# A change to a kernel

A Trainium2 kernel in raw Bass. Each change is traced through the code before it is run; then its result is given, and at the end why.

## The inputs

The reference program's inputs, by name, type and shape:

~~~text
L0_attn_x: float32 [32, 256, 128]
L0_attn_Wq: float32 [128, 128]
L0_attn_bq: float32 [128]
L0_attn_Wk: float32 [128, 128]
L0_attn_bk: float32 [128]
L0_attn_Wv: float32 [128, 128]
L0_attn_bv: float32 [128]
L0_attn_Wo: float32 [128, 128]
L0_attn_bo: float32 [128]
L0_attn_g: float32 [16]
L0_attn_Wg1: float32 [64, 128]
L0_attn_bg1: float32 [64]
L0_attn_Wg2: float32 [16, 64]
L0_attn_bg2: float32 [16]
L0_ffn_gate_w: float32 [128, 4]
L0_ffn_gate_b: float32 [4]
L0_ffn_dp_w1: float32 [128, 64]
L0_ffn_dp_b1: float32 [64]
L0_ffn_dp_w2: float32 [64, 1]
L0_ffn_dp_b2: float32 [1]
L0_ffn_ew1: float32 [4, 128, 256]
L0_ffn_eb1: float32 [4, 256]
L0_ffn_ew2: float32 [4, 256, 128]
L0_ffn_eb2: float32 [4, 128]
L0_c: float32 [32, 128]
L0_wmod: float32 [128, 768]
L1_attn_Wq: float32 [128, 128]
L1_attn_Wkv: float32 [128, 256]
L1_attn_Wo: float32 [128, 128]
L1_ffn_Wg: float32 [128, 8]
L1_ffn_bg: float32 [8]
L1_ffn_W1: float32 [8, 128, 512]
L1_ffn_b1: float32 [8, 512]
L1_ffn_W2: float32 [8, 512, 128]
L1_ffn_b2: float32 [8, 128]
L1_c: float32 [32, 128]
L1_wmod: float32 [128, 768]
~~~

## The kernel

This version passes the check below. Parts that the changes do not touch are left out, as marked.

~~~python
from contextlib import ExitStack
import concourse.bass as bass
from concourse import mybir
F32 = mybir.dt.float32
F16 = mybir.dt.float16
BF16 = mybir.dt.bfloat16
I32 = mybir.dt.int32
ALU = mybir.AluOpType
ACT = mybir.ActivationFunctionType
AX = mybir.AxisListType
B, T, D = 32, 256, 128
P = 128
TT = T // P
NT = B * TT
H, DH = 16, 8
HG = 4
# ... lines 17 to 41 left out
def program(nc, a, out):
    ctx = ExitStack()
    with ctx:
# ... lines 45 to 50 left out
        x_sb = sb("x_sb", [P, NT, D])
        hTr = sb("hT", [P, NT * RW])
        hT = hTr[:, 0:NT * P]
# ... lines 54 to 74 left out
        logit = [sb("logit0", [P, NT, E0]), sb("logit1", [P, NT, E1])]
        blank = shared[:, 2 * NJ * T:2 * NJ * T + 4 * RW].rearrange("p (n c) -> p n c", c=RW)
        comb3 = [sb("comb3_0", [P, NT, 3, E0], BF16)]
# ... lines 78 to 83 left out
        toki = sb("toki", [P, NT], I32)
# ... lines 85 to 87 left out
        slot = sb("slot", [P, NT, 2], I32)
# ... lines 89 to 106 left out
        zdp = sb("zdp", [P, NT, 1])
# ... lines 108 to 111 left out
        identb = sb("identb", [P, P], BF16)
        ones = sb("ones", [P, 1])
        spare = sb("spare", [P, CH])
        maskQ = sb("maskQ", [P, P], BF16)
# ... lines 116 to 124 left out
        stats = sb("stats", [P, NT, 6])
        mean = sb("mean", [P, NT])
        rstd = sb("rstd", [P, NT])
        away = sb("away", [P, NT])
        dev = sb("dev", [P, NT])
        var = sb("var", [P, NT])
# ... lines 131 to 134 left out
        rt = sb("rt", [P, NT, E0])
        rank = sb("rank", [P, NT, E0])
        rt1 = rt[:].rearrange("p n e -> p (n e)")[:, 0:QN * E1].rearrange("p (n e) -> p n e", e=E1)
        rank1 = rank[:].rearrange("p n e -> p (n e)")[:, 0:QN * E1].rearrange("p (n e) -> p n e", e=E1)
        rm = sb("rm", [P, NT, 1])
        kt = sb("kt", [P, NT, 1])
# ... lines 141 to 154 left out
        mx = sb("mx", [P, TT, NJ, HG])
# ... lines 156 to 183 left out
        OP = pb("OP", [P, 2, 512])
        M = pb("M", [P, 2, 512])
        bank = [SP[0][:, 0, :], SP[0][:, 1, :], SP[1][:, 0, :], SP[1][:, 1, :],
                OP[:, 0, :], OP[:, 1, :], M[:, 0, :], M[:, 1, :]]
        g_dram = [nc.dram_tensor(f"g_dram{n}", (B, D), F32, kind="Internal").ap() for n in range(4)]
        gate_dram = nc.dram_tensor("gate_dram", (HG, B, NJ), F32, kind="Internal").ap()
# ... lines 190 to 196 left out
        row_out, row_in, gate_out, gate_in = sem("row_out"), sem("row_in"), sem("gate_out"), sem("gate_in")
# ... lines 198 to 202 left out
        def sems(kind, n, names):
            return {k: sem(f"{kind}{n}_{k}") for k in names.split()}
        norm_s = [sems("norm", 0, "stat z zT h x gelu"),
                  sems("norm", 1, "gelu rexp wload0 wload1 whi wlo")]
        att_s = [sems("att", 0, "proj qkv sq guess rn scaled hi lo turned0 turned1 turned2 vs score exp pv o aT wo wr x var stat z zT h low lg xin"),
                 sems("att", 1, "init stat z2 z2T ha proj raw hi lo vs turned0 turned1 turned2 again0 again1 again2 mfill mred mrow score exp sel pv o aT wo wr x "
# ... lines 209 to 225 left out
        CHUNKS = 4
        CHOSEN = [b1_ + 5 for _, b1_ in PARTS_B]
        def part_of(n):
            q = [b0 <= n < b1_ for b0, b1_ in PARTS_B].index(True)
            return q, n - PARTS_B[q][0]
        def sent_rows(q):
            return 16 * 2 * TT * sum(b1_ - b0 for b0, b1_ in PARTS_B[q % 2:q + 1:2])
        def z3_at(n):
# ... lines 234 to 240 stand in the diff
                return (shared[:] if c < 2 else ksT[:].rearrange("p a j t -> p (a j t)").bitcast(F32))[:, at:at + COLS[0] // 2]
            return free[:, (c % 2) * COLS[l] // 2:(c % 2 + 1) * COLS[l] // 2]
        def weight_part(l, c, part):
            return w16[l][:, c // 2, part, (c % 2) * COLS[l] // 2:(c % 2 + 1) * COLS[l] // 2]
        @block.sync
        def _(sp):
            def weights(l):
                s = norm_s[1]
                for c in range(CHUNKS):
                    if l and c >= 2:
                        sp.wait_ge(s["wlo"], CHUNKS * l + c - 1)
                    sp.dma_start(stage(l, c), a[f"w{c // 2 + 1}_{l}"][:, (c % 2) * COLS[l] // 2:(c % 2 + 1) * COLS[l] // 2]
# ... lines 253 to 258 left out
            for i in range(8):
                sp.dma_start(x_sb[:, i * 8:i * 8 + 8, :], xd[:, i * 8:i * 8 + 8, :]).then_inc(x_in[i], 16)
# ... lines 261 to 264 left out
            def spread(n):
                sp.wait_ge(row_out, 64)
                sp.dma_start(rows[:].rearrange("p b d -> p (b d)"),
                             g_dram[n].rearrange("b d -> (b d)").partition_broadcast(P)).then_inc(row_in, 16)
            spread(0)
            sp.wait_ge(gl_fin, 1)
            sp.dma_start(gate_dram.rearrange("g b j -> b g j"), gs[:].rearrange("b (g j) -> b g j", g=HG)).then_inc(gate_out, 16)
            sp.wait_ge(gate_out, 16)
            for g in range(HG):
                sp.dma_start(gateG[32 * g:32 * g + 32].rearrange("p b j -> p (b j)"),
                             gate_dram[g].rearrange("b j -> (b j)").partition_broadcast(32)).then_inc(gate_in, 16)
# ... lines 276 to 290 left out
            for e in range(E1):
                n = HROWS // BLK // E1
                sp.dma_start(hd[:, n * e:n * e + n, :], blank.rearrange("p n c -> p (n c)").unsqueeze(1).to_broadcast([P, n, 4 * RW])
# ... lines 294 to 306 left out
            def turn_again(b):
                for part, pieces in enumerate((((0, 0, NJ), (1, 0, NJ // 2)), ((1, NJ // 2, NJ),))):
# ... lines 309 to 311 left out
                    for t, j0, j1 in pieces:
                        sp.dma_start(qs3[b % 3][:, j0:j1, t * P:(t + 1) * P],
                                     st2[b % 2][:, 0, t * H + HG * j0:t * H + HG * j1].rearrange("p h f d -> p (h f d)"),
# ... lines 315 to 342 left out
            for c in range(NT // 4):
# ... lines 344 to 347 left out
                if c >= 3:
                    sp.wait_ge(k["done"], c - 2)
                    sp.dma_start(od[:, 4 * (c - 3):4 * (c - 2), :], x_sb[:, 4 * (c - 3):4 * (c - 2), :]).then_inc(y_out, 16)
            for c in range(NT // 4 - 3, NT // 4):
                sp.wait_ge(k["done"], c + 1)
                sp.dma_start(od[:, 4 * c:4 * c + 4, :], x_sb[:, 4 * c:4 * c + 4, :]).then_inc(y_out, 16)
            sp.wait_ge(y_out, 16 * NT // 4)
            phase(sp, 5)
        @block.gpsimd
        def _(pool):
            one_s = ones[:, 0:1].to_broadcast([P, T])
            def weight_low(c):
                s = norm_s[1]
                pool.wait_ge(s["whi"], c + 1)
                pool.tensor_tensor(weight_part(0, c, 1), stage(0, c), weight_part(0, c, 0),
                                   ALU.subtract).then_inc(s["wlo"], 1)
            pool.memset(ident[:], 0.0)
            pool.memset(maskQ[:], 0.0)
# ... lines 366 to 369 left out
            pool.affine_select(out=maskQ[:], in_=maskQ[:], compare_op=ALU.is_ge, fill=NEG,
# ... lines 371 to 373 left out
            pool.tensor_copy(identb[:], ident[:])
# ... lines 375 to 382 left out
            pool.iota(toki[:], pattern=[[1, NT]], base=0, channel_multiplier=NT)
# ... lines 384 to 405 left out
            def causal():
# ... lines 407 to 417 left out
                def low(b):
                    pool.wait_ge(s["hi"], b + 1)
                    heads = qkv[:, 0:2].rearrange("p w t (h d) -> p w (t h) d", d=DH)
                    pool.tensor_tensor(st2[b % 2][:, 0, :, 1, :], heads[:, 0], st2[b % 2][:, 0, :, 0, :], ALU.subtract)
                    pool.tensor_tensor(st2[b % 2][:, 1, :, 2, :], heads[:, 1], st2[b % 2][:, 1, :, 0, :],
                                       ALU.subtract).then_inc(s["lo"], 1)
                def place_v(b):
                    if b >= 3:
                        pool.wait_ge(s["pv"], CH * (b - 2))
                    pool.tensor_tensor(vs3[b % 3][:, :, :, 0:DH].rearrange("p t h d -> p (t h) d"),
                                       qkv[:, 2].rearrange("p t (h d) -> p (t h) d", d=DH),
                                       one_s[:, 0:T].rearrange("p (n d) -> p n d", d=DH), ALU.mult).then_inc(s["vs"], 1)
# ... lines 430 to 436 left out
                for b in range(2):
                    low(b)
                    place_v(b)
                q = n = 0
                for b in range(B):
                    for u in range(CH):
                        select(b, u)
                        if u == 1 and b + 2 < B:
                            low(b + 2)
                            place_v(b + 2)
# ... lines 447 to 456 left out
            def spread_y():
# ... lines 458 to 464 left out
                for c in range(NT // 4):
                    pool.wait_ge(k[f"yin{c % 4}"], 32 * (c // 4 + 1))
                    pool.tensor_tensor(yb[:, c % 4, 0], yb[:, c % 4, 0], yb[:, c % 4, 1], ALU.add).then_inc(k["sum"], 1)
            def dense():
# ... lines 469 to 482 left out
                def lengths(b):
                    pool.wait_ge(s["guess"], b + 1)
                    newton(rn[:, b % 2], n2[:, b % 2], nt[:]).then_inc(s["rn"], 1)
                def place_v(b):
                    pool.wait_ge(s["qkv"], b + 1)
                    if b >= 3:
                        pool.wait_ge(s["pv"], CH * (b - 2))
                    pool.tensor_tensor(vsd[b % 3][:, :, :, 0:DH].rearrange("p t h d -> p (t h) d"),
                                       qkvd[b % 2][:, 2].rearrange("p t (h d) -> p (t h) d", d=DH),
                                       one_s[:, 0:T].rearrange("p (n d) -> p n d", d=DH), ALU.mult).then_inc(s["vs"], 1)
                def deviation(c):
                    at = slice(2 * TT * c, 2 * TT * c + 2 * TT)
                    pool.wait_ge(s["var"], c + 1)
                    newton(rstd[:, at], var[:, at], dev[:, at])
                    pool.drain()
                    pool.tensor_tensor(away[:, at], mean[:, at], rstd[:, at], ALU.mult).then_inc(s["stat"], 1)
# ... lines 499 to 507 stand in the diff
                        deviation((b - 3) // 2)
                    if b + 2 < B:
                        place_v(b + 2)
                    if b >= 4:
# ... lines 512 to 519 stand in the diff
                    low(n)
            def experts(l, E):
                s = exp_s[l]
                def one(g, par):
                    for e in range(1, E):
# ... lines 525 to 541 left out
        def _(act):
# ... lines 543 to 548 left out
            def weight_high(l, c):
                s = norm_s[1]
                act.wait_ge(s[f"wload{c % 2}"], 32 + (16 * (c // 2 + 1) if l else 0))
                act.activation(weight_part(l, c, 0), stage(l, c), ACT.Copy, scale=WSCALE)
                act.drain()
                act.activation(stage(l, c), stage(l, c), ACT.Copy, scale=WSCALE).then_inc(s["whi"], 1)
            def norm(b):
                s = norm_s[0]
                act.wait_ge(s["zT"], b + 1)
                act.activation(hT[:, b * T:(b + 1) * T], bank[b % 2][:, 0:T], ACT.Identity,
                               bias=modT[0][:, SA, b:b + 1], scale=modT[0][:, CA, b:b + 1]).then_inc(s["h"], 1)
            def gate(b):
                s = norm_s[0]
                act.wait_ge(s["x"], b + 1)
# ... lines 563 to 580 stand in the diff
                    act.wait_ge(s["qkv"], b + 1)
                    if b:
                        act.wait_ge(s["guess"], b)
                    act.activation(sq[:], qkvd[b % 2][:, 0:2], ACT.Square).then_inc(s["sq"], 1)
                def high(b):
                    act.wait_ge(s["scaled"], b + 1)
                    if b >= 2:
                        act.wait_ge(s[f"turned{(b - 2) % 3}"], 64 * ((b - 2) // 3 + 1))
                    heads = qkvd[b % 2][:, 0:2].rearrange("p w t (h d) -> p w (t h) d", d=DH)
                    wide = [P, TT * H, 2, DH]
                    act.activation(std[b % 2][:, 0, :, 0:3:2, :], heads[:, 0].unsqueeze(2).to_broadcast(wide), ACT.Copy)
                    act.activation(std[b % 2][:, 1, :, 0:2, :], heads[:, 1].unsqueeze(2).to_broadcast(wide),
                                   ACT.Copy).then_inc(s["hi"], 1)
# ... lines 594 to 599 left out
                def normal(n):
                    act.wait_ge(s["stat"], n // 2 + 1)
                    if n:
                        act.wait_ge(s["zT"], n)
                    for t in range(TT):
                        k = TT * n + t
                        last = act.activation(z[:, 0, t, :], x_sb[:, k, :], ACT.Identity, bias=away[:, k:k + 1],
                                              scale=rstd[:, k:k + 1])
                    last.then_inc(s["z"], 1)
                def enter(n):
                    act.wait_ge(s["zT"], n + 1)
                    if n >= 2:
                        act.wait_ge(s["lg"], n - 1)
                        act.wait_ge(s["low"], n - 1)
                    for dst in (h16[:, 0, n], hcur[:, n % 2, :]):
# ... lines 615 to 630 stand in the diff
                    exp(b, 2)
                    if b + 2 < B:
                        high(b + 2)
                    exp(b, 3)
                    exp(b, 4)
                    if b + 3 < B:
                        square(b + 3)
                    if b >= 3:
                        normal(b - 3)
                    exp(b, 5)
                    exp(b, 6)
# ... lines 642 to 647 stand in the diff
            def router():
                s = norm_s[1]
                act.wait_ge(s["rexp"], 1)
                act.activation(rt[:], rt[:], ACT.Exp).then_inc(s["gelu"], 1)
            def causal():
                s, r = att_s[1], rt_s
                def scaled(dst, tile):
                    return act.activation(dst, x_sb[:, tile, :], ACT.Identity, bias=away[:, tile:tile + 1],
                                          scale=rstd[:, tile:tile + 1])
# ... lines 657 to 676 left out
                def high(b):
                    act.drain()
                    if b >= 2:
                        act.wait_ge(s[f"again{(b - 2) % 3}"], 48 * ((b - 2) // 3 + 1))
                    heads = qkv[:, 0:2].rearrange("p w t (h d) -> p w (t h) d", d=DH)
                    wide = [P, TT * H, 2, DH]
                    act.activation(st2[b % 2][:, 0, :, 0:3:2, :], heads[:, 0].unsqueeze(2).to_broadcast(wide), ACT.Copy)
                    act.activation(st2[b % 2][:, 1, :, 0:2, :], heads[:, 1].unsqueeze(2).to_broadcast(wide),
                                   ACT.Copy).then_inc(s["hi"], 1)
# ... lines 686 to 716 left out
                act.wait_ge(s["stat"], 1)
# ... lines 718 to 721 left out
                for b in range(2):
                    raw(b)
                    high(b)
                z2(2)
                enter(2)
                for b in range(B):
                    exp(b, 0)
                    if b + 2 < B:
                        raw(b + 2)
                        high(b + 2)
                    if b - 1 in CHOSEN:
                        route_exp(CHOSEN.index(b - 1))
# ... lines 734 to 749 left out
                for n in range(B - 5, B + 1):
# ... lines 751 to 756 left out
                    if B - 4 <= n < B:
                        weight_high(1, n - (B - 4))
# ... lines 759 to 814 left out
        def _(dve):
            def first_stats(chunks):
                for i in chunks:
                    dve.wait_ge(x_in[i], 16)
                    for k in range(8):
                        dve.bn_stats(stats[:, 8 * i + k, :], x_sb[:, 8 * i + k, :])
# ... lines 821 to 825 left out
            def rsqrt(y, x, t):
                guess(y, x)
                for _ in range(3):
# ... lines 829 to 835 left out
            def statistics(at=slice(0, NT)):
                m, d, v, raw = mean[:, at], dev[:, at], var[:, at], stats[:, at, :]
                dve.tensor_tensor(m, raw[:, :, 1], raw[:, :, 4], ALU.add)
                dve.tensor_tensor(d, raw[:, :, 1], raw[:, :, 4], ALU.subtract)
                dve.tensor_tensor(v, raw[:, :, 2], raw[:, :, 5], ALU.add)
                dve.drain()
                dve.tensor_scalar(m, m, 0.5, None, ALU.mult)
                dve.tensor_tensor(d, d, d, ALU.mult)
                dve.tensor_scalar(v, v, 1.0 / D, LN_EPS, ALU.mult, ALU.add)
                dve.drain()
                dve.scalar_tensor_tensor(v, d, 0.25, v, ALU.mult, ALU.add)
                dve.drain()
                rsqrt(rstd[:, at], v, d)
            def tile_stats(k, tiles):
                for t in range(tiles):
                    dve.bn_stats(stats[:, k + t, :], x_sb[:, k + t, :])
# ... lines 852 to 869 left out
            def gains():
                dve.wait_ge(g_mm, 1)
                for l in range(2):
                    dve.tensor_copy(graw[:, 2 * l:2 * l + 2, :].rearrange("p n d -> p (n d)"), bank[4 + l][0:B, 2 * D:4 * D])
                dve.drain()
                flat = [v.rearrange("p n d -> p (n d)") for v in (graw, gsign, gmag)]
                dve.tensor_scalar(flat[1], flat[0], 0.0, 2.0, ALU.is_ge, ALU.mult)
                dve.scalar_tensor_tensor(flat[2], flat[0], -1.0, flat[0], ALU.mult, ALU.max)
                dve.drain()
                dve.tensor_scalar(flat[2], flat[2], 0.25, None, ALU.max)
                dve.drain()
                dve.scalar_tensor_tensor(flat[0], flat[1], -1.0, flat[2], ALU.add, ALU.mult).then_inc(g_fin, 1)
            def blanks():
                dve.wait_ge(rt_s["blank"], 1)
                dve.tensor_copy(bidf[:], bidx[:])
                dve.memset(blank[:, :, D:D + 1], float(B * T))
                dve.memset(blank[:, :, D + 3:D + 4], -1.0)
                for g in range(NBLK):
                    dve.tensor_scalar(offg[:, g, :], offi[:], float(g * BLK), None, ALU.add)
                dve.memset(seen[:], 0.0)
                dve.drain().then_inc(rt_s["blank"], 1)
            def bias_rows():
                dve.wait_ge(w_in, 16 * len(LOADS))
                b2w = oT[0:2].rearrange("p j t -> p (j t)")
                dve.tensor_scalar(b2w, b2w, WSCALE, None, ALU.mult)
                dve.drain()
# ... lines 896 to 910 stand in the diff
                dve.wait_ge(gl_exp, 1)
                dve.tensor_scalar(gl[:], gl[:], 1.0, None, ALU.add)
                dve.drain()
                dve.scalar_tensor_tensor(gs[:], gs[:], 1.0, gl[:], ALU.add, ALU.mult)
# ... lines 915 to 929 stand in the diff
                s = att_s[0]
                def take(b):
                    if b >= 2:
                        dve.wait_ge(s["vs"], b - 1)
                    for t in range(TT):
                        dve.wait_ge(s["proj"], TT * b + t + 1)
                        last = dve.tensor_tensor(qkvd[b % 2][:, :, t, :], M[:, t, 0:3 * D].rearrange("p (w d) -> p w d", w=3),
                                                 bqkv[:].rearrange("p (w d) -> p w d", w=3), ALU.add)
                    last.then_inc(s["qkv"], 1)
                def lengths(b):
                    x, y = n2[:, b % 2], rn[:, b % 2]
                    dve.wait_ge(s["sq"], b + 1)
                    dve.tensor_reduce(x.unsqueeze(2), sq[:].rearrange("p w t (h d) -> p (w t h) d", d=DH), AX.X, ALU.add)
                    dve.drain()
                    dve.tensor_scalar(x, x, NORM_EPS ** 2, None, ALU.max)
                    dve.drain()
                    guess(y, x).then_inc(s["guess"], 1)
                def unit(b):
                    heads = qkvd[b % 2][:, 0:2].rearrange("p w t (h d) -> p (w t h) d", d=DH)
                    dve.wait_ge(s["rn"], b + 1)
                    dve.tensor_tensor(heads, heads, rn[:, b % 2].unsqueeze(2).to_broadcast([P, 2 * TT * H, DH]),
                                      ALU.mult).then_inc(s["scaled"], 1)
                def low(b):
                    dve.wait_ge(s["hi"], b + 1)
                    heads = qkvd[b % 2][:, 0:2].rearrange("p w t (h d) -> p w (t h) d", d=DH)
                    wide = [P, TT * H, 2, DH]
                    for w, dst in enumerate((std[b % 2][:, 0, :, 1:4:2, :], std[b % 2][:, 1, :, 2:4, :])):
                        last = dve.tensor_tensor(dst, heads[:, w].unsqueeze(2).to_broadcast(wide),
                                                 std[b % 2][:, w, :, 0:1, :].to_broadcast(wide), ALU.subtract)
                    last.then_inc(s["lo"], 1)
                def tail_t(b, i):
                    dve.wait_ge(s["pv"], CH * b + 4 * i + 4)
                    dve.transpose(oT[:, 2 * i:2 * i + 2, :].rearrange("p j t -> p (j t)"), OP[:, i, :]).then_inc(s["o"], 1)
                def tail_n(b):
# ... lines 964 to 966 left out
                    dve.tensor_tensor(r4, r4, gateG[:, b, :].unsqueeze(2).unsqueeze(3).to_broadcast([P, NJ, T // 32, 1]), ALU.mult)
                    dve.drain()
                    dve.tensor_tensor(an[:].rearrange("p (s j) d -> p j s d", j=NJ), o4[:, :, :, 0:DH],
                                      r4.to_broadcast([P, NJ, T // 32, DH]), ALU.mult)
                    dve.drain()
                    dve.transpose(aT[:], an[:].rearrange("p n d -> p (n d)")).then_inc(s["aT"], 1)
                def tail_w(b):
                    dve.wait_ge(s["wo"], b + 1)
                    w = OP[:, 1, T:T + TT * D].rearrange("p (t d) -> p t d", t=TT)
                    dve.tensor_tensor(ao[:], w, bo[:].unsqueeze(1).to_broadcast([P, TT, D]), ALU.add).then_inc(s["wr"], 1)
                def tail_g(b):
                    dve.drain()
                    dve.tensor_tensor(ao[:], ao[:], rows[:, b:b + 1, :].to_broadcast([P, TT, D]), ALU.mult)
                def tail_x(b):
                    dve.drain()
                    xs = x_sb[:, TT * b:TT * b + TT, :]
                    dve.tensor_tensor(xs, xs, ao[:], ALU.add).then_inc(s["x"], 1)
                def variance(c):
                    at = slice(2 * TT * c, 2 * TT * c + 2 * TT)
# ... lines 986 to 991 left out
                    dve.tensor_scalar(mean[:, at], mv[:, :, 0], -1.0, None, ALU.mult)
                    dve.drain()
                    guess(rstd[:, at], v).then_inc(s["var"], 1)
                def extra(n):
                    nx, par = NX[1], n % 2
                    dve.wait_ge(s["lg"], n + 1)
                    dve.tensor_tensor(xt[:, par], M[:, 1, 0:TT * nx].rearrange("p (t x) -> p t x", t=TT),
                                      bx[1][:].unsqueeze(1).to_broadcast([P, TT, nx]), ALU.add).then_inc(s["xin"], 1)
                def depth(n):
                    nx, par = NX[1], n % 2
                    dve.drain()
                    dve.tensor_copy(logit[0][:, TT * n:TT * n + TT, :], xt[:, par, :, 0:E0])
# ... lines 1004 to 1029 stand in the diff
                    if b + 2 < B:
                        unit(b + 2)
                    if b + 3 < B:
                        take(b + 3)
                    if b:
                        tail_w(b - 1)
                    if b + 2 < B:
                        low(b + 2)
                    if b:
                        tail_g(b - 1)
                    if b + 3 < B:
                        lengths(b + 3)
# ... lines 1042 to 1057 left out
                tile_stats(NT - TT, TT)
# ... lines 1059 to 1062 left out
            def causal():
                s, r = att_s[1], rt_s
                dve.drain()
                statistics()
                dve.scalar_tensor_tensor(away[:], mean[:], -1.0, rstd[:], ALU.mult, ALU.mult)
                dve.drain().then_inc(s["stat"], 1)
# ... lines 1069 to 1074 left out
                def max_row(b, part):
                    at = (slice(0, 3 * H // 2), slice(3 * H // 2, 2 * H))[part]
                    dve.drain()
                    dve.wait_ge(s[f"turned{b % 3}"], 64 * (b // 3 + 1))
                    dve.tensor_scalar(st2[b % 2][:, 0, at, 3, 0:1], mx[:].rearrange("p t j g -> p (t j g)")[:, at].unsqueeze(2),
                                      -1.0 / MSHIFT, None, ALU.mult).then_inc(s["mrow"], 1)
                def tail_t(b, i):
                    dve.wait_ge(s["pv"], CH * b + 4 * i + 4)
                    dve.transpose(oT[:, 2 * i:2 * i + 2, :].rearrange("p j t -> p (j t)"), OP[:, i, :]).then_inc(s["o"], 1)
# ... lines 1084 to 1087 left out
                def tail_n(b, j):
                    dve.tensor_tensor(an[:].rearrange("p (s j) d -> p j s d", j=NJ)[:, 2 * j:2 * j + 2],
                                      o4[:, 2 * j:2 * j + 2, :, 0:DH],
                                      r4[:, 2 * j:2 * j + 2].to_broadcast([P, 2, T // 32, DH]), ALU.mult)
# ... lines 1092 to 1094 left out
                def tail_w(b):
                    dve.wait_ge(s["wo"], b + 1)
                    w = OP[:, 1, T:T + TT * D].rearrange("p (t d) -> p t d", t=TT)
                    dve.tensor_tensor(ao[:], w, rows[:, b:b + 1, :].to_broadcast([P, TT, D]), ALU.mult).then_inc(s["wr"], 1)
                def tail_x(b):
                    dve.drain()
                    xs = x_sb[:, TT * b:TT * b + TT, :]
# ... lines 1102 to 1105 left out
                def stats3(c):
                    at = slice(8 * c, 8 * c + 8)
                    dve.drain()
                    dve.wait_ge(s["z2"], 4 * c + 4)
                    statistics(at)
                    dve.scalar_tensor_tensor(away[:, at], mean[:, at], -1.0, rstd[:, at], ALU.mult, ALU.mult)
                    dve.drain().then_inc(s["stat3"], 1)
                def low3(n):
# ... lines 1114 to 1116 left out
                    dve.tensor_tensor(hh[:, n % 2, 1, :], hcur[:, n % 2, :], hh[:, n % 2, 0, :],
                                      ALU.subtract).then_inc(s["lo3"], 1)
                def logits(n):
                    dve.wait_ge(s["lg"], n + 1)
                    dve.tensor_tensor(logit[1][:, TT * n:TT * n + TT, :],
                                      M[:, 0, 0:TT * E1].rearrange("p (t x) -> p t x", t=TT),
                                      bx[3][:].unsqueeze(1).to_broadcast([P, TT, E1]), ALU.add).then_inc(s["xin"], 1)
                dve.wait_ge(row_in, 48)
# ... lines 1125 to 1128 left out
                for b in range(B):
# ... lines 1130 to 1150 left out
                    if b - 1 in CHOSEN:
                        ranks(CHOSEN.index(b - 1))
# ... lines 1153 to 1157 left out
                    if b in CHOSEN:
                        choose(CHOSEN.index(b))
                    if b - 1 in CHOSEN:
                        place(CHOSEN.index(b - 1))
# ... lines 1162 to 1172 left out
                for n in range(B - 5, B):
# ... lines 1174 to 1177 left out
                    else:
                        weight_low(n - (B - 4))
# ... lines 1180 to 1186 left out
            def weight_low(c):
                s = norm_s[1]
                dve.wait_ge(s["whi"], CHUNKS + c + 1)
                dve.tensor_tensor(weight_part(1, c, 1), stage(1, c), weight_part(1, c, 0), ALU.subtract).then_inc(s["wlo"], 1)
            def choose(q):
# ... lines 1192 to 1196 left out
                order = desc[:].unsqueeze(1).to_broadcast(wide)
                src = L
                for k in range(2):
# ... lines 1200 to 1202 left out
                    dve.tensor_tensor(top[k], src, (best, second_l[:, 0:n])[k].to_broadcast(wide), ALU.is_equal)
# ... lines 1204 to 1208 left out
                    dve.tensor_tensor(top[k], top[k], kt[:, 0:n].to_broadcast(wide), ALU.is_equal)
# ... lines 1210 to 1220 left out
                dve.tensor_tensor(second[:, 0:n], second_l[:, 0:n], best, ALU.subtract).then_inc(r["m2"], 1)
                dve.drain().then_inc(r["sel"], 1)
                dve.tensor_reduce(nblk[:].unsqueeze(2), picked.rearrange("p n e -> p e n"), AX.X, ALU.add)
                dve.drain()
                dve.tensor_tensor(seen[:], seen[:], nblk[:], ALU.add)
            def ranks(q):
# ... lines 1227 to 1229 left out
                dve.tensor_tensor(rank1[:, 0:n], M[:, 0, 0:n * E1].rearrange("p (n e) -> p n e", e=E1),
                                  base_e[:].unsqueeze(1).to_broadcast([P, n, E1]), ALU.add).then_inc(r["posE"], 1)
# ... lines 1232 to 1295 left out
            def blocks():
                k = blk_s
                def take(g):
                    dve.wait_ge(k["xT"], g + 1)
                    if g >= 2:
                        dve.wait_ge(k["hid"], F1 * (g - 1))
                    dve.tensor_copy(hg[:, g % 2].rearrange("p v n -> p (v n)"), bank[6 + g % 2].bitcast(F16)).then_inc(k["xE"], 1)
# ... lines 1303 to 1316 left out
                def low(g, f):
                    dve.wait_ge(k["relu"], F1 * g + f + 1)
                    dve.tensor_tensor(hid1[:, g % 2, f, 1, :], relu[:, f, :], hid1[:, g % 2, f, 0, :],
                                      ALU.subtract).then_inc(k["lo"], 1)
                def leave(g):
                    dve.wait_ge(k["y"], g + 1)
                    dve.tensor_tensor(ys[:, g % 4], bank[4 + g % 2].rearrange("p (n d) -> p n d", d=D),
                                      gain[:, g % 4].unsqueeze(2).to_broadcast([P, 4, D]), ALU.mult).then_inc(k["yE"], 1)
                take(0)
                for g in range(NBLK):
                    targets(g)
                    low(g, 0)
                    low(g, 1)
                    low(g, 2)
                    if g + 1 < NBLK:
                        take(g + 1)
                    low(g, 3)
# ... lines 1334 to 1336 left out
                dve.wait_ge(row_in, 64)
                for c in range(NT // 4):
                    dve.wait_ge(k["sum"], c + 1)
                    y = yb[:, c % 4, 0].rearrange("p (b t) d -> p b t d", t=TT)
                    for b in range(2):
                        dve.tensor_tensor(xo[:, 2 * b:2 * b + 2, :], y[:, b], rows[:, 2 * c + b:2 * c + b + 1, :].to_broadcast([P, TT, D]), ALU.mult)
                    dve.drain().then_inc(k["comb"], 1)
                    xs = x_sb[:, 4 * c:4 * c + 4, :]
                    dve.tensor_tensor(xs, xs, xo, ALU.add)
                    dve.drain().then_inc(k["done"], 1)
            def route(n, l, E):
                s = norm_s[n]
# ... lines 1349 to 1361 left out
                for o in range(E - 1):
                    n_after = E - 1 - o
                    beats.append(cmp[:, at:at + NT * n_after].rearrange("p (n e) -> p n e", e=n_after))
                    at += NT * n_after
                    dve.tensor_tensor(beats[o], L[:, :, o:o + 1].to_broadcast([P, NT, n_after]),
# ... lines 1367 to 1375 left out
                dve.tensor_tensor(rank[:, :, 0:E], rank[:, :, 0:E], rt[:, :, 0:E], ALU.subtract)
                dve.drain()
                kept = kt[:].to_broadcast([P, NT, E]) if l == 0 else None
# ... lines 1379 to 1382 left out
                dve.tensor_tensor(rt[:, :, 0:E], L[:], rm[:].to_broadcast([P, NT, E]), ALU.subtract)
# ... lines 1384 to 1391 left out
                dve.tensor_tensor(rt[:, :, 0:E], rt[:, :, 0:E], rm[:].to_broadcast([P, NT, E]), ALU.mult)
                for part in range(3):
                    dve.drain()
                    dve.tensor_copy(comb3[l][:, :, part, :], rt[:, :, 0:E])
                    if part < 2:
                        dve.drain()
                        dve.tensor_tensor(rt[:, :, 0:E], rt[:, :, 0:E], comb3[l][:, :, part, :], ALU.subtract)
                each = slice(0, 3 * E)
# ... lines 1400 to 1405 left out
                dve.tensor_copy(pick[l][:], pk.unsqueeze(2).to_broadcast([3 * E, E, P]))
            def experts(l, E, F):
# ... lines 1408 to 1412 left out
                def low(g, e):
                    for f in range(F):
                        k = e * F + f
                        dve.wait_ge(s["relu"], E * F * g + k + 1)
                        dve.tensor_tensor(hid[:, e % 2, f, 1, :], relu[:, k % 4, :], hid[:, e % 2, f, 0, :],
                                          ALU.subtract).then_inc(s["lo"], 1)
# ... lines 1419 to 1433 left out
                def finish(g, first=False):
# ... lines 1435 to 1437 left out
                    for k in range(2):
                        v = bank[7].rearrange("p (t d) -> p t d", d=D)[:, 2 * k:2 * k + 2, :]
                        dve.scalar_tensor_tensor(xo[:, 2 * k:2 * k + 2, :], v, 1.0 / WSCALE,
                                                 rows[:, bass.ds(2 * g + k, 1), :].to_broadcast([P, TT, D]),
                                                 ALU.mult, ALU.mult)
                    dve.drain()
                    xs = x_sb[:, bass.ts(g, GT), :]
                    dve.tensor_tensor(xs, xs, xo, ALU.add).then_inc(s["done"], 1)
                def one(g, par, prev=True, nxt=True, first=False):
                    for e in range(E):
                        low(g, e)
# ... lines 1449 to 1465 left out
                if l == 0:
                    dve.drain()
                    tile_stats(NT - GT, GT)
# ... lines 1469 to 1471 left out
            dve.wait_ge(row_in, 32)
# ... lines 1473 to 1480 left out
        def _(pe):
# ... lines 1482 to 1496 left out
            def norm(b):
                s = norm_s[0]
# ... lines 1499 to 1503 left out
                last.then_inc(s["zT"], 1)
            def gate(b):
                s = norm_s[0]
                pe.wait_ge(s["h"], b + 1)
                if b >= 2:
                    pe.wait_ge(s["gelu"], b - 1)
                pe.matmul(bank[2 + b % 2][0:HID, 0:T], wx[0][:], hT[:, b * T:(b + 1) * T],
                          start=True, stop=True).then_inc(s["x"], 1)
# ... lines 1512 to 1521 stand in the diff
                    if b:
                        pe.wait_ge(s["qkv"], b)
                    if b >= 7:
                        pe.wait_ge(s["xin" if t else "h"], b - 6)
                    pe.matmul(M[:, t, 0:3 * D], hT[:, b * T + t * P:b * T + (t + 1) * P], wqkv[0][:],
                              start=True, stop=True).then_inc(s["proj"], 1)
# ... lines 1528 to 1541 left out
                def values(b, u):
# ... lines 1543 to 1550 left out
                    for k in range(TT):
                        for i in range(2):
                            g = 2 * (u % 2) + i
                            c = (j % 2) * T
                            last = pe.matmul(OP[32 * g:32 * g + 32, j // 2, c:c + T],
                                             vsd[b % 3][:, k, HG * j + g, :],
                                             pt[:, u % 4, i, k * T:k * T + T],
                                             start=(k == 0), stop=(k == TT - 1),
                                             skip_group_check=True, tile_position=(0, 32 * g))
                    last.then_inc(s["pv"], 1)
                def tail_wo(b):
                    pe.wait_ge(s["aT"], b + 1)
                    to = OP[:, 1, T:T + TT * D]
# ... lines 1564 to 1567 left out
                def turn(n):
# ... lines 1569 to 1574 left out
                    last.then_inc(s["zT"], 1)
                def router(n):
                    nx = NX[1]
                    pe.wait_ge(s["h"], n + 1)
                    if n:
                        pe.wait_ge(s["xin"], n)
                    for t in range(TT):
# ... lines 1582 to 1597 stand in the diff
                        if CH * b + u >= 2:
                            values((CH * b + u - 2) // CH, (u - 2) % CH)
                        if u == 1 and b + 3 < B:
                            for t in range(TT):
                                project(b + 3, t)
# ... lines 1603 to 1614 left out
            def experts(l, E, F):
                s = exp_s[l]
                PARTS = [(0, 0), (0, 1), (1, 0)]
                def weights(g, par, first=False):
                    if not first:
                        pe.wait_ge(s["done"], g - 2)
                    for t in range(GT):
                        last = pe.transpose(bank[7][0:3 * E, 0:GTOK // 2].bitcast(BF16)[:, t * P:(t + 1) * P],
                                            comb3[l][:, GT * g + t].rearrange("p r e -> p (r e)"), identb[:])
# ... lines 1624 to 1678 left out
            def causal():
# ... lines 1680 to 1693 left out
                def project(b, t):
                    if t == 0:
                        pe.wait_ge(s["ha"], b + 1)
                        if b == 0:
                            pe.wait_ge(s["ha"], 2)
                        if b == 1:
                            pe.wait_ge(s["raw"], 1)
                        for q, at in enumerate(CHOSEN):
                            if b - 4 == at:
                                pe.wait_ge(r["posE"], q + 1)
                    else:
                        if b == 1:
                            pe.wait_ge(s["raw"], 2)
                        if b >= 2:
                            pe.wait_ge(s["mred"], 12 * (b - 1))
                        if b >= 8:
                            pe.wait_ge(s["h3"], b - 7)
                    pe.matmul(M[:, t, 0:3 * D], ha2[:, b % 2, t * P:(t + 1) * P], wqkv[1][:],
                              start=True, stop=True).then_inc(s["proj"], 1)
                def fill(b, k):
# ... lines 1714 to 1722 left out
                    if k < 4:
                        v = to.rearrange("p (j k) -> p j k", j=4)
                        pe.matmul(v[:, :, :], identb[:], maskQ[:].unsqueeze(1).to_broadcast([P, 4, P]),
                                  start=True, stop=False, skip_group_check=True)
                        js, q0, kn = range(4), 0, P
                    else:
                        v = to.rearrange("p (j k) -> p j k", j=2)
                        pe.matmul(v[:, :, P:T], identb[:], maskQ[:].unsqueeze(1).to_broadcast([P, 2, P]),
                                  start=True, stop=False, skip_group_check=True)
                        js, q0, kn = (2 * (k // 4) - 2, 2 * (k // 4) - 1), P, T
                    for n, j in enumerate(js):
                        last = pe.matmul(v[:, n, :], qs3[b % 3][32 * g:32 * g + 3 * DH, j, q0:q0 + P],
                                         ks3[b % 3][32 * g:32 * g + 3 * DH, j, 0:kn], start=False, stop=True,
                                         skip_group_check=True, tile_position=(32 * g, 0))
                    last.then_inc(s["mfill"], 1)
                def score(b, u):
# ... lines 1739 to 1744 left out
                    for k in range(TT):
                        q0 = P if k else 0
                        for i in range(2):
                            r0 = 32 * (2 * (u % 2) + i)
                            last = pe.matmul(SP[u % 2][:, i, k * T:k * T + T - q0],
                                             ks3[b % 3][r0:r0 + 32, j, k * P:(k + 1) * P], qs3[b % 3][r0:r0 + 32, j, q0:T],
                                             start=True, stop=True, skip_group_check=True, tile_position=(r0, 0))
                    last.then_inc(s["score"], 1)
                def values(b, u):
# ... lines 1754 to 1761 left out
                    for k in range(TT):
                        q0 = P if k else 0
                        for i in range(2):
                            g = 2 * (u % 2) + i
                            c = (j % 2) * T
                            last = pe.matmul(OP[32 * g:32 * g + 32, j // 2, c + q0:c + T],
                                             vs3[b % 3][:, k, HG * j + g, :],
                                             pt[:, u % 4, i, k * T:k * T + T - q0],
                                             start=(k == 0), stop=(k == TT - 1),
                                             skip_group_check=True, tile_position=(0, 32 * g))
                    last.then_inc(s["pv"], 1)
                def tail_wo(b):
                    pe.wait_ge(s["aT"], b + 1)
                    to = OP[:, 1, T:T + TT * D]
# ... lines 1776 to 1874 left out
            def positions(q):
# ... lines 1876 to 1886 left out
                pe.matmul(to, ones16[:], seen16[:].unsqueeze(1).to_broadcast([P, n, E1]),
                          start=False, stop=True, skip_group_check=True).then_inc(r["pos"], 1)
            def blocks():
                k = blk_s
                PARTS = [(0, 0), (0, 1), (1, 0)]
                def take(g):
                    pe.wait_ge(k[f"in{g % 4}"], 16 * (g // 4 + 1))
                    if g >= 2:
                        pe.wait_ge(k["xE"], g - 1)
                    to = bank[6 + g % 2].bitcast(F16).rearrange("p (v g n) -> p v g n", v=2, g=4)
                    for r in range(4):
                        for v in range(2):
                            last = pe.transpose(to[:, v, r, :], xg[:, g % 4, r, v * D // 2:(v + 1) * D // 2].bitcast(F16), ident16[:])
                    last.then_inc(k["xT"], 1)
# ... lines 1901 to 1997 left out
~~~

## The check

Each version is built for the chip and then run in the instruction-level simulator with its race detector on. The run must end, and the outputs must be finite and agree with the reference within bounds. A version can fail by a data race, a semaphore race, a deadlock, NaN or inf, wrong values, a read of memory that it has not written, or a refusal by the build. The simulator fills memory that was never written with NaN and refuses most reads of bytes that still belong to an earlier tile.

## Change 1, to the kernel above

~~~diff
--- before.py
+++ after.py
@@ -234,7 +234,6 @@
             return z[:, n % 2 if n >= B - 4 else 1]
         def z3_bank(n):
             return bank[n % 2] if n >= B - 5 else M[:, 1]
-        HEAD = 8
         def stage(l, c):
             if l == 0:
                 at = (1536, 7424, 0, 512)[c]
@@ -499,9 +498,23 @@
                 def low(n):
                     pool.wait_ge(s["h"], n + 1)
                     pool.tensor_tensor(h16[:, 1, n], hcur[:, n % 2, :], h16[:, 0, n], ALU.subtract).then_inc(s["low"], 1)
-                for b in range(2):
-                    lengths(b)
-                    place_v(b)
+                def ln(b):
+                    n = norm_s[0]
+                    pool.wait_ge(n["stat"], 1 if b < 12 else 2)
+                    if b >= 2:
+                        pool.wait_ge(n["zT"], b - 1)
+                    for t in range(TT):
+                        k = slice(TT * b + t, TT * b + t + 1)
+                        last = pool.tensor_scalar(z[:, b % 2, t, :], x_sb[:, TT * b + t, :], mean[:, k], rstd[:, k],
+                                                  ALU.subtract, ALU.mult)
+                    last.then_inc(n["z"], 1)
+                for b in range(B):
+                    ln(b)
+                    if b == 13:
+                        lengths(0)
+                place_v(0)
+                lengths(1)
+                place_v(1)
                 lengths(2)
                 for b in range(B):
                     if b >= 3 and b % 2:
@@ -512,8 +525,8 @@
                         low(b - 4)
                     if b + 3 < B:
                         lengths(b + 3)
-                    if b < CHUNKS:
-                        weight_low(b)
+                    if 1 <= b <= CHUNKS:
+                        weight_low(b - 1)
                 low(B - 4)
                 deviation(B // 2 - 1)
                 for n in range(B - 3, B):
@@ -563,18 +576,16 @@
                 act.activation(gact[:, b % 2], bank[2 + b % 2][0:HID, 0:T], ACT.Gelu, bias=bx[0][:, 0:1],
                                accum_out=gsum[:, b:b + 1]).then_inc(s["gelu"], 1)
             def gates(n):
-                if n:
-                    gate(n - 1)
                 if n < B:
                     norm(n)
+                if n >= 2:
+                    gate(n - 2)
             def sigmoid():
                 act.wait_ge(gl_in, 1)
                 act.activation(gl[:], gl[:], ACT.Exp, scale=-1.0)
                 act.activation(gs[:], gst[:], ACT.Exp, scale=-1.0)
                 act.drain().then_inc(gl_exp, 1)
             act.wait_ge(mod_cp, 2)
-            for n in range(HEAD):
-                gates(n)
             def dense():
                 s = att_s[0]
                 def square(b):
@@ -615,16 +626,13 @@
                         last = act.activation(dst, M[:, 0, 0:T], ACT.Identity, bias=modT[0][:, SB, n:n + 1],
                                               scale=modT[0][:, CB, n:n + 1])
                     last.then_inc(s["h"], 1)
-                steps = [(square, 0), (square, 1), (high, 0), (square, 2), (high, 1)]
-                for n in range(HEAD, B + 1):
+                steps = {9: [(square, 0)], 17: [(square, 1)], 20: [(high, 0)], 26: [(square, 2)]}
+                for n in range(B + 2):
                     gates(n)
-                    k = n - HEAD
-                    if k % 4 == 1 and k // 4 < 5:
-                        step, b = steps[k // 4]
+                    for step, b in steps.get(n, []):
                         step(b)
-                for c in range(CHUNKS):
-                    weight_high(0, c)
                 sigmoid()
+                high(1)
                 for b in range(B):
                     exp(b, 0)
                     exp(b, 1)
@@ -642,6 +650,8 @@
                     if b >= 3:
                         enter(b - 3)
                     exp(b, 7)
+                    if b < CHUNKS:
+                        weight_high(0, b)
                 for n in range(B - 3, B):
                     normal(n)
                     enter(n)
@@ -896,15 +906,6 @@
                 dve.tensor_copy(b2r[:], b2w)
                 dve.drain()
                 dve.scalar_tensor_tensor(b2r[:], b2r[:], ident[0:2, 1:2], b2w, ALU.mult, ALU.subtract)
-            def ln(b):
-                s = norm_s[0]
-                if b >= 2:
-                    dve.wait_ge(s["zT"], b - 1)
-                for t in range(TT):
-                    k = slice(TT * b + t, TT * b + t + 1)
-                    last = dve.tensor_scalar(z[:, b % 2, t, :], x_sb[:, TT * b + t, :], mean[:, k], rstd[:, k],
-                                             ALU.subtract, ALU.mult)
-                last.then_inc(s["z"], 1)
             def static_gate():
                 dve.wait_ge(gl_mm, 1)
                 dve.scalar_tensor_tensor(gl[:], bank[4][0:B, 0:H], 1.0 / T, bg2[:], ALU.mult, ALU.add).then_inc(gl_in, 1)
@@ -915,15 +916,12 @@
                 dve.drain()
                 dve.reciprocal(gs[:], gs[:]).then_inc(gl_fin, 1)
             conditions()
-            first_stats(range(2))
+            blanks()
+            first_stats(range(3))
             dve.drain()
-            statistics(slice(0, 16))
+            statistics(slice(0, 24))
+            dve.drain().then_inc(norm_s[0]["stat"], 1)
             modulations()
-            for b in range(HEAD):
-                ln(b)
-            first_stats(range(2, 8))
-            dve.drain()
-            statistics(slice(16, NT))
             o4 = oT[:].rearrange("p j (s c) -> p j s c", c=32)
             r4 = rs[:].rearrange("p (j s) o -> p j s o", j=NJ)
             def dense():
@@ -1004,26 +1002,32 @@
                     for t in range(TT):
                         dve.scalar_tensor_tensor(xt[:, par, t, E0:nx], xt[:, par, t, E0:nx], 0.0, dpw2[:],
                                                  ALU.max, ALU.mult, accum_out=zdp[:, TT * n + t, :])
-                steps = {1: [(take, 0)], 3: [(lengths, 0)], 5: [(take, 1)], 7: [(lengths, 1)], 8: [(unit, 0)], 10: [(low, 0)],
-                         12: [(take, 2)], 14: [(lengths, 2)], 16: [(unit, 1)], 18: [(low, 1)]}
-                for n in range(HEAD, B):
-                    ln(n)
-                    for step, b in steps.get(n - HEAD, []):
-                        if step is take:
-                            dve.drain()
-                        step(b)
-                    if n - HEAD == 6:
-                        gains()
-                dve.drain()
+                first_stats(range(3, 6))
+                take(0)
+                first_stats(range(6, 8))
+                lengths(0)
+                dve.drain()
+                statistics(slice(24, NT))
+                dve.drain().then_inc(norm_s[0]["stat"], 1)
+                take(1)
+                lengths(1)
+                unit(0)
+                low(0)
+                gains()
+                dve.drain()
+                take(2)
+                lengths(2)
                 bias_rows()
-                blanks()
                 static_gate()
-                dve.drain()
-                dve.wait_ge(gate_in, 16 * HG)
-                dve.wait_ge(row_in, 16)
+                unit(1)
+                low(1)
+                dve.drain()
                 for b in range(B):
                     if b >= 4:
                         extra(b - 4)
+                    if b == 1:
+                        dve.wait_ge(gate_in, 16 * HG)
+                        dve.wait_ge(row_in, 16)
                     if b:
                         tail_t(b - 1, 1)
                         tail_n(b - 1)
@@ -1512,10 +1516,8 @@
             def gates(n):
                 if n < B:
                     norm(n)
-                if n:
-                    gate(n - 1)
-            for n in range(HEAD):
-                gates(n)
+                if n >= 2:
+                    gate(n - 2)
             def dense():
                 s = att_s[0]
                 def project(b, t):
@@ -1582,16 +1584,18 @@
                         last = pe.matmul(M[:, 1, t * nx:(t + 1) * nx], hcur[:, n % 2, t * P:(t + 1) * P], wx[1][:],
                                          start=True, stop=True)
                     last.then_inc(s["lg"], 1)
-                for n in range(HEAD, B + 1):
+                for n in range(B + 2):
                     gates(n)
-                    k = n - HEAD
-                    if k in (0, 4, 11):
+                    if n in (4, 11, 20):
                         for t in range(TT):
-                            project((0, 4, 11).index(k), t)
+                            project((4, 11, 20).index(n), t)
                 pe.wait_ge(norm_s[0]["gelu"], B)
                 pe.wait_ge(g_fin, 1)
                 pe.matmul(bank[4][0:B, 0:H], gsum[:], wg2[:], start=True, stop=True).then_inc(gl_mm, 1)
                 pe.wait_ge(gl_in, 1)
+                for _ in range(12):
+                    pe.matmul(OP[:, 1, :].rearrange("p (n q) -> p n q", n=4), identb[:],
+                              maskQ[:].unsqueeze(1).to_broadcast([P, 4, P]), start=True, stop=True, skip_group_check=True)
                 for b in range(B):
                     for u in range(CH):
                         score(b, u)
~~~

### Trace

1. Hunks in order.
- `HEAD` is removed.
- Pool gains `ln(b)`: it reads `x_sb`, `mean`, `rstd`, writes `z[:, b % 2]`, and uses norm `stat`, `z`, `zT`. All 32 run before `place_v(0)`, with `lengths(0)` after `ln(13)`. `weight_low` shifts by one trip.
- ACT `gates(n)` becomes `norm(n)` then `gate(n - 2)`. Its steps sit at n = 9, 17, 20, 26; `high(1)` follows `sigmoid`; `weight_high` moves into the main loop.
- DVE loses `ln`. `blanks` runs early, statistics are split 24/40 tiles with `stat` increments, and the `gate_in`/`row_in` waits move to b = 1.
- PE `gates` lags by two, projects at n = 4, 11, 20, and gains twelve matmuls into `OP[:, 1]` (bank 5).

2. Are mean and rstd ready for `ln`? `statistics(slice(0, 24))` covers tiles 0 to 23, so b = 0 to 11, and its drain carries `stat` 1. `ln(12)` needs tiles 24 and 25 and waits for 2. The second `drain().then_inc` follows `statistics(slice(24, NT))`. `stat` is a name in `norm_s[0]`. The split matches the constant 12.

3. Is the new Pool instruction legal? `tensor_scalar` reads and writes SBUF, with [P, 1] scalars. GpSimd touches no PSUM here. Slot reuse: `ln(b)` waits `zT >= b - 1`, so the transpose of b - 2 is over. Each partition's values come from the same partition, so no Pool core reads another core's output.

4. Does PE read `hT` before it is written? The printed body of `project` starts with `if b:` and has no wait on norm `h`. At n = 4, `gate(2)` has waited `h >= 3`, covering batch 0. At n = 11, `gate(9)` covers batch 1; at n = 20, `gate(18)` covers batch 2. M is handed over by `qkv`: project(1) waits 1, project(2) waits 2.

5. The twelve matmuls: identb [128, 128] bf16 and maskQ broadcast to [128, 4, 128] give 512 fp32 columns, one bank. Who reads bank 5 earlier? `gains` does, and PE waits `g_fin` before them; `static_gate` reads bank 4 and signals `gl_in`. Later `values` uses `start=(k == 0)` on the same engine. Pool wrote maskQ before its first `z` increment, on which these matmuls now depend through the transposes. No conflict is visible.

6. First half of the start-up chain. DVE `lengths(0)` waits `sq` 1, from ACT at n = 9. That needs `norm(9)`, `zT` 10, and `ln(9)` under `stat` 1. It also needs `qkv` 1 from `take(0)`, fed by PE at n = 4. DVE then posts `stat` 2 and Pool proceeds to `ln(12)`. `take(1)` needs `proj` 4 from n = 11, which needs only `z` 12. `lengths(1)` waits `sq` 2 from ACT at n = 17, which needs `guess` 1 and `qkv` 2. Pool's `lengths(0)` after `ln(13)` needs `guess` 1, already given. `unit(0)` needs `rn` 1, given after that. ACT at n = 20, `high(0)`, waits `scaled` 1 from `unit(0)`; DVE is past `lengths(1)` by then. `low(0)` follows `hi` 1. Up to n = 20 everything moves.

7. Second half. DVE goes on to `gains` and `take(2)`. `take` opens with `if b >= 2: dve.wait_ge(s["vs"], b - 1)`, so take(2) waits `vs >= 1`. Who gives `vs` 1? Only Pool's `place_v(0)`, which now stands after the whole loop ending in `ln(31)`. ACT at n = 26 runs `norm(26)` and `gate(24)`, then `square(2)`, whose first line is `act.wait_ge(s["qkv"], b + 1)`, that is `qkv >= 3`, the increment of take(2). ACT stops there with norm `h` at 27 and `gelu` at 25.

8. Can Pool reach `place_v(0)` while ACT stands at 27? `ln(31)` waits `zT >= 30`, which is `norm(29)` on PE. PE at n = 27: norm(27) and gate(25) with `h` 26 and `gelu` 24, fine. At n = 28: norm(28), then gate(26) with `h` 27 and `gelu` 25, fine. At n = 29: norm(29) transposes into bank[29 % 2] = bank 1, last read by ACT `norm(27)`, which gives `h` 28. That read has not happened. If PE norm waits for its bank (`h >= b - 1` = 28), it never proceeds. The cycle is then ACT square(2) → take(2) → place_v(0) → ln(31) → PE norm(29) → ACT norm(27), behind square(2) on the same in-order queue.

9. Is that wait there? Five lines of PE `norm` are left out. In the old order, `gate(n - 1)` at trip b - 1 had already waited `h >= b - 1` before norm(b), so an explicit wait was not strictly needed. With the new lag, norm(b) follows gate(b - 3), which waits only `h >= b - 2`. If the omitted lines hold no bank wait, transpose b can overwrite bank[b % 2] while ACT `norm(b - 2)` reads it: an unordered pair in one bank, which the Trainium skill's PSUM page calls a collision. So one of the two faults holds for any content of those lines. The five-line gap fits a `z` wait, a guarded `h` wait, and a loop of transposes; `gate` has the same guarded form for its own banks.

10. Was the cycle closed in the old order? There Pool ran `place_v(0)` right after `lengths(0)`, independent of any `ln`, so `vs` 1 came early. The hunk moved it behind all 32 without moving take(2) or square(2) to match. The trip numbers do not help: square(2) would need ACT to have issued norm(27) first.

11. Remaining places. `blanks` early needs Pool's `blank` increment, in lines left out. The DVE `modulations` no longer precede `z`; its banks are not shown. The `gate_in` and `row_in` waits at b = 1 stand before `tail_n(0)` and `tail_g(0)`, the first printed readers of gateG and rows. `weight_high(0, b)` at trip b precedes `weight_low(b)` at Pool trip b + 1.

12. Weighing: with a bank wait in PE `norm`, the stop at ACT n = 26 is certain on every schedule. Without it, the race on banks 0 and 1 comes first. The first reading is the likelier, so the forecast is a deadlock, with the bank race as the alternative.

Verdict before the run: it deadlocks (chance of passing: 6 in 100).

### Result

The version deadlocked.

~~~text
DeadlockException: Deadlock detected!
simulate(): machine quiescent with 12 timeline(s) still parked — deadlock:
  Core 0: DVE waits for PL, PL waits for PE, PE waits for ACT, ACT waits for DVE.
  Core 0: DVE is stuck at I-10990 (EventSemaphore, just before kernel.py:934): att0_vs (Sem151) is 0 and must be >= 1. PL I-1551 (TensorTensor, kernel.py:489) would add 1, but comes 2 instructions after I-1548, where PL is stuck; 31 more instructions would add to it.
  Core 0: PL is stuck at I-1548 (TensorScalarPtr, kernel.py:508): norm0_zT (Sem130) is 29 and must be >= 30. PE I-17016 (Matmult, kernel.py:1507) would add 1, but comes 1 instruction after I-17015, where PE is stuck; 2 more instructions would add to it.
  Core 0: PE is stuck at I-17015 (Matmult, kernel.py:1507): norm0_h (Sem131) is 27 and must be >= 28. ACT I-5077 (Activation, kernel.py:571) would add 1, but comes 2 instructions after I-5074, where ACT is stuck; 4 more instructions would add to it.
  Core 0: ACT is stuck at I-5074 (EventSemaphore, just before kernel.py:595): att0_qkv 
~~~

## Trying a fix

Steps 7, 8 and 10 found this cycle. DVE's `att0_vs` 0 of 1 is take(2); Pool's `norm0_zT` 29 of 30 is ln(31); PE's `norm0_h` 27 of 28 is norm(29). The cut ACT line ends at `att0_qkv`, square(2). `place_v(0)` must leave the queue's tail.

~~~diff
--- before.py
+++ after.py
@@ -513,5 +513,5 @@
                     if b == 13:
                         lengths(0)
-                place_v(0)
+                        place_v(0)
                 lengths(1)
                 place_v(1)
~~~

At b = 13 `place_v(0)` needs only `qkv` 1, already given before `guess` 1. Then `vs` 1 frees take(2), `qkv` 3 frees square(2), and norm(27) follows. `lengths(1)` may stay last, since unit(1) comes after `static_gate`. No count or space changes. The remaining risk is a fault hidden behind the stop: the main loop's new `weight_high` places with staging memory in left-out lines, the early `blanks`, or the twelve matmuls. Chance of passing: 72 in 100.

The patched version passed the check.

The run confirms the one-line move for the simulator; the patched version was not run on a chip. It cures the fault: `vs` 1 no longer needs `ln(31)`, and no wait is dropped or added. Given up is `ln(14)` following `lengths(0)` directly. `place_v(1)` may stay last, since its printed waiter, `take(3)`, stands in the main loop. No run tested the early `blanks`, the new `weight_high` places or the twelve matmuls alone.

## Why change 1 failed

The code decides this case: each engine runs its queue in order, so an increment queued behind a wait cannot help to meet that wait. Before the change the `ln` calls stood on DVE, and `place_v(0)` followed `lengths(0)` on Pool with no `ln` in front of it.

A chip would hang too (not run): these are semaphore waits in the program, and the Trainium skill's page on debugging hangs names unsatisfiable waits as a cause.

The trace in hindsight. The forecast before the first run was right, by the right cause. Steps 7 and 8 decided it, and their values agree with the message.

Step 6 says too much with "which needs only `z` 12". Before `project(1, t)` at trip 11, PE also passes `gate(9)`, with `h` >= 10 and `gelu` >= 8, and `qkv` >= 1. All can be met there, so the conclusion stands.

Step 10 says too much with "independent of any `ln`". In the old order `lengths(0)` on Pool waited for `guess` 1, and DVE gave it only after `ln(11)`. No `ln` stood before `place_v(0)` on the Pool queue, and it needed none of the last trips, so the old cycle was open all the same.

Steps 8, 9 and 12 rested on the left-out lines of PE `norm`. The message settles them: PE is parked on a wait for `h`, one instruction before the one that adds to `zT`. The bank wait therefore exists, and the bank race of step 9 does not arise in the failing version or in the patched version, which leaves PE unchanged. Step 11's `blank` increment also lay in left-out lines; the pass settles it for the simulator.

To carry over. When a loop of work moves onto another engine's in-order queue ahead of existing steps, list the increments of each step now queued behind it, and check whether any engine that feeds the loop's later trips, directly or through other engines, waits for one of them first.
